# A change to a kernel

A Trainium2 kernel in raw Bass. Each change is traced through the code before it is run; then its result is given, and at the end why.

## The inputs

The reference program's inputs, by name, type and shape:

~~~text
L0_attn_x: float32 [4, 512, 128]
L0_attn_qkv_w: float32 [384, 128]
L0_attn_qkv_b: float32 [384]
L0_attn_proj_w: float32 [128, 128]
L0_attn_proj_b: float32 [128]
L0_attn_rel_emb: float32 [16, 199, 8]
L0_ffn_gate_w: float32 [8, 128]
L0_ffn_w1: float32 [8, 128, 352]
L0_ffn_w2: float32 [8, 352, 128]
L0_ffn_w3: float32 [8, 128, 352]
L0_ffn_sw1: float32 [128, 192]
L0_ffn_sw2: float32 [192, 128]
L0_ffn_sw3: float32 [128, 192]
~~~

## The kernel

This version passes the check below. Parts that the changes do not touch are left out, as marked.

~~~python
from contextlib import ExitStack
import concourse.bass as bass
from concourse import mybir
ALU = mybir.AluOpType
ACT = mybir.ActivationFunctionType
AX = mybir.AxisListType.X
F32 = mybir.dt.float32
F32R = mybir.dt.float32r
BF16 = mybir.dt.bfloat16
P = 128
B, N, D = 4, 512, 128
NT = N // P
E, EH, SH = 8, 352, 192
EPS = 1e-5
H, HD = 16, 8
NJ = H // 4
REACH = 99
NREL = 2 * REACH + 1
RW = NREL + 1
WIN = P + 2 * (REACH + 1)
OFF = P - (REACH + 1)
NEG = -1e8
QW = 232
QL = 32
QP = QL + NREL + QL + 1
ROW = H * QP
QS = P * (ROW + 1)
SCALE = float(1.0 / (8.0 ** 0.5))
def chunks(width):
    return [(c, min(P, width - c)) for c in range(0, width, P)]
EC, SC = chunks(EH), chunks(SH)
XC = [SC] + [EC] * E
UNITS = [(x, c) for x in range(E + 1) for c in range(len(XC[x]))]
NU = len(UNITS)
QT_CHUNKS = [[t for t in (qt - 1, qt, qt + 1) if 0 <= t < NT] for qt in range(NT)]
def head_steps():
    steps = []
    for n in range(NT * H + H):
        if n < NT * H:
            steps += [("dot", n), ("score", n)]
        if 0 <= n - 2 < NT * H:
            steps += [("turn", n - 2), ("exp", n - 2)]
        m = n - 3
        if 0 <= m < NT * H:
            steps.append(("pv", m))
            if m % H == H - 1:
                steps.append(("keep", m // H))
        if m >= H:
            qt = m // H - 1
            steps += {0: [("back", qt)], 2: [("norm", qt)], 4: [("oT", qt)], 6: [("proj", qt), ("add", qt)]}.get(m % H, [])
    return steps
STEPS = head_steps()
TURNED = [s for s in STEPS if s[0] in ("turn", "back", "oT", "proj")]
def slot(kind, n):
    return 4 + TURNED.index((kind, n)) % 3
class Count:
    def __init__(self, sem, *pers):
        self.sem, self.pers = sem, pers
    def wait_before(self, eng, b):
        k, turn = b
        eng.wait_ge(self.sem, turn * self.pers[k] + B * sum(self.pers[:k]))
    def wait(self, eng, b, n):
        k, turn = b
        eng.wait_ge(self.sem, turn * self.pers[k] + (B * sum(self.pers[:k]) + n))
def macaron_kernel(nc, x_d, gate_d, w1_d, w2_d, w3_d, sw1_d, sw2_d, sw3_d, wq_d, wk_d, wv_d, bq_d, bk_d, bv_d,
                   wp_d, bp_d, rel_d, ident_d, part_d, tri_d, out_d, scratch, qk_d, v_d):
    with ExitStack() as ctx:
        def sb(name, shape, dt=F32):
            return ctx.enter_context(nc.sbuf_tensor(name, shape, dt))
        def count(name, *pers):
            return Count(ctx.enter_context(nc.semaphore(name)), *pers)
        def sem(name):
            return ctx.enter_context(nc.semaphore(name))
        bank = ctx.enter_context(nc.psum_tensor("bank", [P, 8, 512], F32))
        w1 = sb("w1", [P, E, EH]); w3 = sb("w3", [P, E, EH]); w2 = sb("w2", [P, E, len(EC), D])
        sw1 = sb("sw1", [P, SH]); sw3 = sb("sw3", [P, SH]); sw2 = sb("sw2", [P, len(SC), D])
        gate = sb("gate", [P, E])
        wq = sb("wq", [P, NJ, P]); wk = sb("wk", [P, NJ, P]); wv = sb("wv", [P, D]); wp = sb("wp", [P, D])
        bq = sb("bq", [P, NJ]); bk = sb("bk", [P, NJ]); bks = sb("bks", [P, NJ]); bv = sb("bv", [P, D]); bp = sb("bp", [P, D])
# ... lines 80 to 83 left out
        mhalf = sb("mhalf", [P, NT])
        x = sb("x", [P, B * NT, D])
        stats = sb("stats", [P, NT, 6]); mv = sb("mv", [P, NT, 2]); ve = sb("ve", [P, NT]); rstd = sb("rstd", [P, NT])
        xn = sb("xn", [P, NT, D]); xnT = sb("xnT", [P, N])
        gmax = sb("gmax", [P, NT]); gl = sb("gl", [P, NT, E]); gp = sb("gp", [P, NT, E]); gsum = sb("gsum", [P, NT])
        ginv = sb("ginv", [P, NT]); above = sb("above", [P, NT, E, E]); level = sb("level", [P, NT, E, E])
        rank = sb("rank", [P, NT, E]); comb = sb("comb", [P, NT, E])
        th = sb("th", [P, 2, N]); hs = sb("hs", [P, 2, N]); gT = sb("gT", [P, 2, len(EC), N]); acc = sb("acc", [P, NT, D])
        hi = sb("hi", [P, 2, N], F32R); lo = sb("lo", [P, 2, N])
        qk = sb("qk", [P, 2 * NJ, N], F32R); v = sb("v", [P, NT, H, HD + 1])
        NR = 2 * NJ
        band = sb("band", [P, NR * 4 * 2 * QP])
        rl = band[:].rearrange("p (n g t r) -> p n g t r", n=NR, g=4, t=2)
        skew = band[:, 0:2 * H * WIN].rearrange("p (a h w) -> p a h w", a=2, h=H)
        sc = sb("sc", [P, 3, 3 * P]); smax = sb("smax", [P, 4])
        pT = sb("pT", [P, 2, 3 * P])
        oT = sb("oT", [P, N]); orec = sb("orec", [P, H]); on = sb("on", [P, 2, H, HD]); onT = sb("onT", [P, 2, P]); xb = sb("xb", [P, NT, D])
        s_g0 = sem("s_g0"); s_wsh = sem("s_wsh"); s_w = sem("s_w"); s_wffn = sem("s_wffn"); s_x = sem("s_x"); s_cst = sem("s_cst"); s_fill = sem("s_fill"); s_rel = sem("s_rel")
        paced = sem("paced")
        s_stats = count("s_stats", 2 * NT, NT); s_mv = count("s_mv", 2 * NT, NT); s_ve = count("s_ve", 2, 1)
        s_rstd = count("s_rstd", 2, 1); s_xn = count("s_xn", 2, 1); s_tr = count("s_tr", 2, 1); s_xnT = count("s_xnT", 2, 1)
        s_gate = count("s_gate", 1, 1); s_gl = count("s_gl", 2, 2); s_gp = count("s_gp", 1, 1); s_gv = count("s_gv", 8, 8)
        s_comb = count("s_comb", 1, 1)
        s_h = count("s_h", NU, NU); s_th = count("s_th", NU, NU); s_hs = count("s_hs", NU, NU); s_g = count("s_g", NU, NU)
        s_y = count("s_y", E + 1, E + 1); s_acc = count("s_acc", E + 1, E + 1)
        s_v = count("s_v", 1); s_vb = count("s_vb", 1)
        s_p = count("s_p", 2 * NJ); s_hi = count("s_hi", 2 * NJ); s_lo = count("s_lo", 2 * NJ); s_qk = count("s_qk", 2 * NJ)
        s_r = count("s_r", NR); s_rl = [count(f"s_rl{i}", NR // 2) for i in range(2)]
        s_rw = [count(f"s_rw{i}", 32 * NR // 2, 0) for i in range(2)]
        s_qkvw = count("s_qkvw", 32, 0); s_flushed = sem("s_flushed"); s_band = sem("s_band")
        s_tile = [count(f"s_tile{i}", 0, 32) for i in range(NT)]
        s_sk = [count(f"s_sk{i}", 0, 64 * NT // 2) for i in range(2)]
        NH = NT * H
# ... lines 117 to 120 left out
        block = ctx.enter_context(nc.Block())
        def hold(eng):
            eng.sem_inc(paced, 1)
        def xt(b, t):
            return x[:, bass.ds(b[1] * NT + t, 1), :].rearrange("p a d -> p (a d)")
        def scores_window(qt):
            return (REACH + 1 if qt == 0 else 0), (WIN - (REACH + 1) if qt == NT - 1 else WIN)
        @block.sync
        def _(sp):
            for k in range(B):
                sp.dma_start(x[:, k * NT:(k + 1) * NT, :], x_d[k].rearrange("(t p) d -> p t d", p=P)).then_inc(s_x, 16)
                if k == 0:
                    for dst, src in ((ident, ident_d), (gate, gate_d), (tri, tri_d)):
                        sp.dma_start(dst[:], src).then_inc(s_g0, 16)
                    sp.dma_start(sw1[:], sw1_d).then_inc(s_wsh, 16)
                    sp.dma_start(sw3[:], sw3_d).then_inc(s_wsh, 16)
                    for c, (r, m) in enumerate(SC):
                        sp.dma_start(sw2[0:m, c, :], sw2_d[r:r + m, :]).then_inc(s_wsh, 16)
            sp.dma_start(w1[:], w1_d.rearrange("e d h -> d e h")).then_inc(s_wffn, 16)
            sp.dma_start(w3[:], w3_d.rearrange("e d h -> d e h")).then_inc(s_wffn, 16)
            for c, (r, m) in enumerate(EC):
                sp.dma_start(w2[0:m, :, c, :], w2_d[:, r:r + m, :].rearrange("e p d -> p e d")).then_inc(s_wffn, 16)
            for dst, src in ((wq, wq_d), (wk, wk_d), (wv, wv_d), (wp, wp_d), (bq, bq_d), (bk, bk_d), (bv, bv_d), (bp, bp_d),
                             (part, part_d), (rel, rel_d)):
                sp.dma_start(dst[:], src).then_inc(s_w, 16)
            sp.sem_inc(s_flushed, 1)
            with sp.Fori(0, B) as turn:
                b = (0, turn)
                s_vb.wait(sp, b, 1)
                hold(sp)
                s_qk.wait(sp, b, 2 * NJ)
                hold(sp)
                sp.dma_start(qk_d[bass.ds(turn, 1)].rearrange("a p f -> (a p) f"),
                             qk[:].bitcast(F32).rearrange("p j n -> p (j n)")).then_inc(s_qkvw.sem, 16)
                sp.dma_start(v_d[bass.ds(turn, 1)].rearrange("a p f -> (a p) f"),
                             v[:].rearrange("p t h d -> p (t h d)")).then_inc(s_qkvw.sem, 16)
                for n in range(NR):
                    pair, j = divmod(n, NJ)
                    s_rl[n % 2].wait(sp, b, n // 2 + 1)
                    hold(sp)
                    for i in range(2):
                        dst = bass.AP(scratch.tensor, scratch.offset + turn * QS + ((2 * pair + i) * NT * QS + 4 * j * QP),
                                      [[ROW + 1, P], [QP, 4], [1, QP - 1]])
                        sp.dma_start(dst, rl[:, n, :, i, 0:QP - 1]).then_inc(s_rw[n % 2].sem, 16)
                for i in range(2):
                    s_rw[i].wait(sp, b, 32 * NR // 2)
                    hold(sp)
                s_qkvw.wait(sp, b, 32)
                hold(sp)
                sp.sem_inc(s_flushed, 1)
            sp.wait_ge(s_band, 1)
            with sp.Fori(0, B) as turn:
                b = (1, turn)
                def load_tile(turn, t):
                    sp.dma_start(qk[:, :, t * P:(t + 1) * P].bitcast(F32),
                                 qk_d[bass.ds(turn, 1)].rearrange("a p (j n) -> (a p) j n", n=N)[:, :, t * P:(t + 1) * P])\
                        .then_inc(s_tile[t].sem, 16)
                    sp.dma_start(v[:, t].rearrange("p h d -> p (h d)"),
                                 v_d[bass.ds(turn, 1)].rearrange("a p (t f) -> (a p) t f", t=NT)[:, t, :])\
                        .then_inc(s_tile[t].sem, 16)
                s_tr.wait_before(sp, b)
                hold(sp)
                for qt in range(NT):
# ... lines 184 to 189 left out
                    for a in range(4):
                        src = bass.AP(scratch.tensor, scratch.offset + turn * (NT * QS) + (qt * QS + 32 * a * (ROW + 1) + QL - 1),
                                      [[ROW, 32], [QP, H], [1, QW]])
                        sp.dma_start(skew[32 * a:32 * a + 32, qt % 2, :, 32 * a:32 * a + QW], src).then_inc(s_sk[qt % 2].sem, 16)
            sp.wait_ge(s_out, 16 * B)
        @block.gpsimd
        def _(pool):
            nc.gpsimd.memset(mhalf[:], -0.5).then_inc(s_cst, 1)
            pool.wait_ge(s_cst, 1)
            def rsqrt(b, l):
                s_ve.wait(pool, b, l + 1)
                nc.gpsimd.tensor_tensor(rstd[:], ve[:], mhalf[:], ALU.pow).then_inc(s_rstd.sem, 1)
            with pool.Fori(0, B) as turn:
                b = (0, turn)
                rsqrt(b, 0)
                rsqrt(b, 1)
            pool.wait_ge(s_flushed, B + 1)
            nc.gpsimd.memset(band[:, 0:2 * H * WIN], NEG).then_inc(s_band, 1)
            with pool.Fori(0, B) as turn:
                b = (1, turn)
                rsqrt(b, 0)
        @block.vector
        def _(dve):
            def layernorm(b, l):
                if l == 1:
                    s_acc.wait(dve, b, E + 1)
                    hold(dve)
                if b[0] == 1:
                    s_x2.wait(dve, b, NT)
                    hold(dve)
                for t in range(NT):
                    nc.vector.bn_stats(stats[:, t, :], xt(b, t)).then_inc(s_stats.sem, 1)
                s_stats.wait(dve, b, l * NT + NT)
                hold(dve)
                for t in range(NT):
                    nc.vector.bn_aggr(mv[:, t, :], stats[:, t, :]).then_inc(s_mv.sem, 1)
                s_mv.wait(dve, b, l * NT + NT)
                nc.vector.tensor_scalar(ve[:], mv[:, :, 1], EPS, None, ALU.add).then_inc(s_ve.sem, 1)
                s_rstd.wait(dve, b, l + 1)
                hold(dve)
                for t in range(NT):
                    ins = nc.vector.tensor_scalar(xn[:, t, :], xt(b, t), mv[:, t, 0:1],
                                                  rstd[:, t:t + 1], ALU.subtract, ALU.mult)
                ins.then_inc(s_xn.sem, 1)
            def gating(b):
                def step(ins, n):
                    ins.then_inc(s_gv.sem, 1)
                    s_gv.wait(dve, b, n)
                logits = bank[:, 7, 0:NT * E].rearrange("p (t e) -> p t e", e=E)
                s_gate.wait(dve, b, 1)
                nc.vector.tensor_reduce(gmax[:], logits, AX, ALU.max).then_inc(s_gl.sem, 1)
                s_gl.wait(dve, b, 1)
                nc.vector.tensor_tensor(gl[:], logits, gmax[:].unsqueeze(2).broadcast_to([P, NT, E]),
                                        ALU.subtract).then_inc(s_gl.sem, 1)
                s_gp.wait(dve, b, 1)
                other = gp[:].unsqueeze(2).broadcast_to([P, NT, E, E])
                own = gp[:].unsqueeze(3).broadcast_to([P, NT, E, E])
                step(nc.vector.tensor_tensor(above[:], other, own, ALU.is_gt), 1)
                step(nc.vector.tensor_tensor(level[:], other, own, ALU.is_ge), 2)
                step(nc.vector.tensor_tensor(level[:], level[:], tri[:].unsqueeze(1).broadcast_to([P, NT, E, E]),
                                             ALU.mult), 3)
                step(nc.vector.tensor_tensor(above[:], above[:], level[:], ALU.max), 4)
                nc.vector.tensor_reduce(rank[:], above[:], AX, ALU.add).then_inc(s_gv.sem, 1)
                nc.vector.tensor_reduce(gsum[:], gp[:], AX, ALU.add).then_inc(s_gv.sem, 1)
                s_gv.wait(dve, b, 6)
                nc.vector.reciprocal(ginv[:], gsum[:]).then_inc(s_gv.sem, 1)
                nc.vector.scalar_tensor_tensor(comb[:], rank[:], 1.5, gp[:], ALU.is_lt, ALU.mult).then_inc(s_gv.sem, 1)
                s_gv.wait(dve, b, 8)
                nc.vector.scalar_tensor_tensor(comb[:], comb[:], 0.25, ginv[:].unsqueeze(2).broadcast_to([P, NT, E]),
                                               ALU.mult, ALU.mult).then_inc(s_comb.sem, 1)
            def hidden(b, u):
                xi, c = UNITS[u]
                m = XC[xi][c][1]
                n = u
                s_th.wait(dve, b, n + 1)
                nc.vector.scalar_tensor_tensor(hs[0:m, u % 2, :], th[0:m, u % 2, :], 1.0, bank[0:m, u % 2, :],
                                               ALU.add, ALU.mult).then_inc(s_hs.sem, 1)
                s_hs.wait(dve, b, n + 1)
                nc.vector.tensor_tensor(gT[0:m, xi % 2, c, :], hs[0:m, u % 2, :], bank[0:m, 2 + u % 2, :],
                                        ALU.mult).then_inc(s_g.sem, 1)
            def gather(b, xi):
                n = xi
                s_y.wait(dve, b, n + 1)
                hold(dve)
                if xi == 1:
                    s_comb.wait(dve, b, 1)
                    hold(dve)
                if xi:
                    s_acc.wait(dve, b, n)
                    hold(dve)
                for t in range(NT):
                    w = comb[:, t, xi - 1:xi] if xi else 0.25
                    before = acc[:, t, :] if xi else xt(b, t)
                    after = acc[:, t, :] if xi < E else xt(b, t)
                    ins = nc.vector.scalar_tensor_tensor(after, bank[:, 4 + xi % 2, t * D:(t + 1) * D], w, before,
                                                         ALU.mult, ALU.add)
                ins.then_inc(s_acc.sem, 1)
            def ffn(b):
                layernorm(b, 0)
                gating(b)
                u = 0
                for xi in range(E + 1):
                    for c in range(len(XC[xi])):
                        hidden(b, u)
                        u += 1
                    if xi:
                        gather(b, xi - 1)
                gather(b, E)
            def split(b, i):
                wide = bank[:, 4 + i % 2, :]
                bias = (bq if i < NJ else bk)[:, i % NJ:i % NJ + 1]
                s_hi.wait(dve, b, i + 1)
                whole = part[:, 2:3] if i < NJ else part[:, 5:6]
                nc.vector.tensor_scalar(lo[:, i % 2, :], wide, bias, whole, ALU.add, ALU.mult).then_inc(s_lo.sem, 1)
                s_lo.wait(dve, b, i + 1)
                keep = part[:, 0:1] if i < NJ else part[:, 3:4]
                nc.vector.scalar_tensor_tensor(qk[:, i, :], hi[:, i % 2, :].bitcast(F32), keep, lo[:, i % 2, :], ALU.mult, ALU.add).then_inc(s_qk.sem, 1)
            def relative(b, n):
                s_r.wait(dve, b, n + 1)
                src = bank[:, 4 * (n % 2):4 * (n % 2) + 4, 0:2 * RW].rearrange("p g (t r) -> p g t r", t=2)[:, :, :, 0:NREL]
                nc.vector.tensor_copy(rl[:, n, :, :, QL:QL + NREL], src).then_inc(s_rl[n % 2].sem, 1)
            def scores(b, n):
                qt, h = divmod(n, H)
                lo_c, hi_c = scores_window(qt)
                s_s.wait(dve, b, n + 1)
                hold(dve)
                if h == 0:
                    s_sk[qt % 2].wait(dve, b, 64 * (qt // 2 + 1))
                    hold(dve)
                if n >= 3:
                    s_t.wait(dve, b, n - 2)
                    hold(dve)
                nc.vector.tensor_tensor_reduce(sc[:, n % 3, OFF + lo_c:OFF + hi_c], bank[:, n % 4, lo_c:hi_c],
                                               skew[:, qt % 2, h, lo_c:hi_c], 1.0, -3e38, ALU.add, ALU.max,
                                               smax[:, n % 4:n % 4 + 1]).then_inc(s_sc.sem, 1)
                s_sc.wait(dve, b, n + 1)
                nc.vector.tensor_scalar(sc[:, n % 3, OFF + lo_c:OFF + hi_c], sc[:, n % 3, OFF + lo_c:OFF + hi_c],
                                        smax[:, n % 4:n % 4 + 1], None, ALU.subtract).then_inc(s_low.sem, 1)
            def normalize(b, qt):
                o = bank[:, slot("back", qt), :].rearrange("p (h d) -> p h d", h=H)
                s_back.wait(dve, b, qt + 1)
                nc.vector.reciprocal(orec[:], o[:, :, HD]).then_inc(s_orec.sem, 1)
                s_orec.wait(dve, b, qt + 1)
                nc.vector.tensor_tensor(on[:, qt % 2], o[:, :, 0:HD], orec[:].unsqueeze(2).broadcast_to([P, H, HD]),
                                        ALU.mult).then_inc(s_on.sem, 1)
            def project(b, qt):
                s_y2.wait(dve, b, qt + 1)
                hold(dve)
                nc.vector.tensor_tensor(xt(b, qt), bank[:, slot("proj", qt), 0:D],
                                        xb[:, qt, :], ALU.add).then_inc(s_x2.sem, 1)
            nc.vector.memset(v[:], 1.0).then_inc(s_fill, 1)
            nc.vector.memset(sc[:], NEG).then_inc(s_fill, 1)
            for n in range(NR):
                nc.vector.memset(rl[:, n, :, :, 0:QL], NEG).then_inc(s_fill, 1)
                nc.vector.memset(rl[:, n, :, :, QL + NREL:QP], NEG).then_inc(s_fill, 1)
            dve.wait_ge(s_fill, 2 + 2 * NR)
            dve.wait_ge(s_w, 16 * 10)
            nc.vector.tensor_copy(rel_hi[:], rel[:]).then_inc(s_rel, 1)
            nc.vector.tensor_scalar(bks[:], bk[:], SCALE, None, ALU.mult).then_inc(s_rel, 1)
            dve.wait_ge(s_rel, 1)
            fl = "p j r -> p (j r)"
            nc.vector.tensor_scalar(rel[:], rel[:], part[:, 4:5], None, ALU.mult).then_inc(s_rel, 1)
            dve.wait_ge(s_rel, 3)
            nc.vector.scalar_tensor_tensor(relr[:].rearrange(fl), rel_hi[:].bitcast(F32).rearrange(fl), part[:, 3:4],
                                           rel[:].rearrange(fl), ALU.mult, ALU.add).then_inc(s_rel, 1)
            dve.wait_ge(s_x, 16 * B)
            with dve.Fori(0, B) as turn:
                b = (0, turn)
# ... lines 358 to 362 left out
                nc.vector.tensor_tensor(v[:, :, :, 0:HD],
                                        bank[:, 7, :].rearrange("p (t h d) -> p t h d", t=NT, h=H),
                                        bv[:].rearrange("p (h d) -> p h d", h=H).unsqueeze(1).broadcast_to([P, NT, H, HD]),
                                        ALU.add).then_inc(s_vb.sem, 1)
                for i in range(2 * NJ):
                    split(b, i)
# ... lines 369 to 385 left out
        def _(act):
            def flip(b, l):
                s_tr.wait(act, b, l + 1)
                nc.scalar.copy(xnT[:], bank[:, 6, :]).then_inc(s_xnT.sem, 1)
            def ffn(b):
                flip(b, 0)
                s_gl.wait(act, b, 2)
                nc.scalar.activation(gp[:], gl[:], ACT.Exp).then_inc(s_gp.sem, 1)
                for u, (xi, c) in enumerate(UNITS):
                    m = XC[xi][c][1]
                    n = u
                    s_h.wait(act, b, n + 1)
                    if u >= 2:
                        s_hs.wait(act, b, n - 1)
                    nc.scalar.activation(th[0:m, u % 2, :], bank[0:m, u % 2, :], ACT.Tanh, scale=0.5).then_inc(s_th.sem, 1)
            with act.Fori(0, B) as turn:
                b = (0, turn)
                ffn(b)
                flip(b, 1)
                act.wait_ge(s_w, 16 * 10)
                act.wait_ge(s_rel, 2)
                for i in range(2 * NJ):
                    s_p.wait(act, b, i + 1)
                    if i >= 2:
                        s_qk.wait(act, b, i - 1)
                    if i < NJ:
                        nc.scalar.activation(hi[:, i % 2, :], bank[:, 4 + i % 2, :], ACT.Identity,
                                             bias=bq[:, i % NJ:i % NJ + 1]).then_inc(s_hi.sem, 1)
                    else:
                        nc.scalar.activation(hi[:, i % 2, :], bank[:, 4 + i % 2, :], ACT.Identity, scale=SCALE,
                                             bias=bks[:, i % NJ:i % NJ + 1]).then_inc(s_hi.sem, 1)
                for n in range(1, NR, 2):
                    s_r.wait(act, b, n + 1)
                    src = bank[:, 4 * (n % 2):4 * (n % 2) + 4, 0:2 * RW].rearrange("p g (t r) -> p g t r", t=2)[:, :, :, 0:NREL]
                    nc.scalar.copy(rl[:, n, :, :, QL:QL + NREL], src).then_inc(s_rl[n % 2].sem, 1)
            with act.Fori(0, B) as turn:
                b = (1, turn)
                for kind, n in STEPS:
                    if kind == "exp":
                        qt = n // H
                        w = len(QT_CHUNKS[qt]) * P
                        s_t.wait(act, b, n + 1)
                        if n >= 2:
                            s_pv.wait(act, b, n - 1)
                        nc.scalar.activation(pT[:, n % 2, 0:w], bank[:, slot("turn", n), 0:w], ACT.Exp).then_inc(s_pT.sem, 1)
                    if kind == "keep":
                        s_pv.wait(act, b, (n + 1) * H)
                        if n >= 1:
                            s_back.wait(act, b, n)
                        nc.scalar.copy(oT[:], bank[:, 7, :]).then_inc(s_keep.sem, 1)
                    if kind == "oT":
                        s_ot.wait(act, b, n + 1)
                        if n >= 2:
                            s_y2.wait(act, b, n - 1)
                        nc.scalar.copy(onT[:, n % 2, :], bank[:, slot("oT", n), 0:P]).then_inc(s_onT.sem, 1)
                ffn(b)
                s_acc.wait(act, b, E + 1)
                hold(act)
                act.dma_start(out_d[bass.ds(turn, 1)].rearrange("a (t p) d -> p (a t) d", p=P),
                             x[:, bass.ds(turn * NT, NT), :]).then_inc(s_out, 16)
        @block.tensor
        def _(pe):
            pe.wait_ge(s_g0, 16 * 3)
            mm = nc.tensor.matmul
            def flip(b, l):
                s_xn.wait(pe, b, l + 1)
                for t in range(NT):
                    ins = nc.tensor.transpose(bank[:, 6, t * P:(t + 1) * P], xn[:, t, :], ident[:])
                ins.then_inc(s_tr.sem, 1)
                s_xnT.wait(pe, b, l + 1)
            def up(b, u):
                xi, c = UNITS[u]
                r, m = XC[xi][c]
                if u >= 2:
                    s_g.wait(pe, b, u - 1)
                a, g3 = (w1[:, xi - 1, r:r + m], w3[:, xi - 1, r:r + m]) if xi else (sw1[:, r:r + m], sw3[:, r:r + m])
                mm(bank[0:m, u % 2, :], a, xnT[:], start=True, stop=True)
                mm(bank[0:m, 2 + u % 2, :], g3, xnT[:], start=True, stop=True).then_inc(s_h.sem, 1)
            def down(b, xi):
                n = xi
                last = sum(len(XC[i]) for i in range(xi + 1))
                s_g.wait(pe, b, last)
                if xi >= 2:
                    s_acc.wait(pe, b, n - 1)
                for t in range(NT):
                    for c, (r, m) in enumerate(XC[xi]):
                        w = w2[0:m, xi - 1, c, :] if xi else sw2[0:m, c, :]
                        ins = mm(bank[:, 4 + xi % 2, t * D:(t + 1) * D], gT[0:m, xi % 2, c, t * P:(t + 1) * P], w,
                                 start=(c == 0), stop=(c == len(XC[xi]) - 1))
                ins.then_inc(s_y.sem, 1)
            def ffn(b):
                flip(b, 0)
                for t in range(NT):
                    ins = mm(bank[:, 7, t * E:(t + 1) * E], xnT[:, t * P:(t + 1) * P], gate[:], start=True, stop=True)
                ins.then_inc(s_gate.sem, 1)
                pe.wait_ge(s_wsh, 16 * 4)
                u = 0
                for xi in range(E + 1):
                    for c in range(len(XC[xi])):
                        if u == len(SC):
                            pe.wait_ge(s_wffn, 16 * 5)
                        up(b, u)
                        u += 1
                    if xi:
                        down(b, xi - 1)
                down(b, E)
            with pe.Fori(0, B) as turn:
                b = (0, turn)
                ffn(b)
                flip(b, 1)
                pe.wait_ge(s_w, 16 * 10)
                pe.wait_ge(s_rel, 4)
                for t in range(NT):
                    ins = mm(bank[:, 7, t * D:(t + 1) * D], xnT[:, t * P:(t + 1) * P], wv[:], start=True, stop=True)
                ins.then_inc(s_v.sem, 1)
                for i in range(2 * NJ):
                    if i >= 2:
                        s_lo.wait(pe, b, i - 1)
                    w = (wq if i < NJ else wk)[:, i % NJ, :]
                    mm(bank[:, 4 + i % 2, :], w, xnT[:], start=True, stop=True).then_inc(s_p.sem, 1)
                for n in range(NR):
                    pair, j = divmod(n, NJ)
                    if n == 0:
                        s_qk.wait(pe, b, 2 * NJ)
                    if n == 1:
                        s_vb.wait(pe, b, 1)
                    if n >= 2:
                        s_rl[n % 2].wait(pe, b, n // 2)
                    for i in range(2):
                        for g in range(4):
                            r = slice(32 * g, 32 * g + 32)
                            q4 = qk[r, j, 2 * pair + i:N:4]
                            ins = mm(bank[:, 4 * (n % 2) + g, i * RW:(i + 1) * RW], q4, relr[r, j, :], start=True, stop=True)
                    ins.then_inc(s_r.sem, 1)
                for i in range(2):
                    s_rl[i].wait(pe, b, NR // 2)
                    hold(pe)
            with pe.Fori(0, B) as turn:
                b = (1, turn)
                def free_slot(kind, n):
                    i = TURNED.index((kind, n))
                    if i >= 3:
                        was, m = TURNED[i - 3]
                        {"turn": s_pT, "back": s_on, "oT": s_onT, "proj": s_x2}[was].wait(pe, b, m + 1)
                for kind, n in STEPS:
                    qt, h = divmod(n, H)
                    if kind == "dot":
# ... lines 533 to 536 left out
                        if n >= 4:
                            s_sc.wait(pe, b, n - 3)
                        if h == 0:
                            for t in QT_CHUNKS[qt]:
                                s_tile[t].wait(pe, b, 32)
                                hold(pe)
                        ins = mm(bank[:, n % 4, lo_c:hi_c], qk[r, j, qt * P:(qt + 1) * P], qk[r, NJ + j, k0 + lo_c:k0 + hi_c],
                                 start=True, stop=True)
                        ins.then_inc(s_s.sem, 1)
                    if kind == "turn":
                        tiles = QT_CHUNKS[qt]
                        first = tiles[0] - qt + 1
                        out = bank[:, slot("turn", n), 0:len(tiles) * P]
# ... lines 550 to 583 left out
_OUTS = [((B, N, D), "float32")]
def kernel(**inputs):
# ... lines 586 to 590 left out
    def copies(w):
        w = w.reshape(NJ, 4, 1, HD, -1)
        return _np.broadcast_to(w, (NJ, 4, 4, HD, w.shape[-1])).reshape(NJ, P, -1)
# ... lines 594 to 598 left out
        for at, low in ((0, c % 2), (3, c // 2)):
# ... lines 600 to 602 left out
    arrays = {
# ... lines 604 to 606 left out
        "bq": copies(bqkv[0])[:, :, 0].T, "bk": copies(bqkv[1])[:, :, 0].T, "bv": _np.tile(bqkv[2], (P, 1)),
        "wp": a["attn_proj_w"].T, "bp": _np.tile(a["attn_proj_b"], (P, 1)),
# ... lines 609 to 615 left out
    args = [nc.dram_tensor(f"in_{k}", v.shape, _mybir.dt.from_np(v.dtype), kind="ExternalInput").ap() for k, v in by_name.items()]
    for i, (shape, dtype) in enumerate(_OUTS):
        args.append(nc.dram_tensor(f"out_{i}", shape, _mybir.dt.from_np(_np.dtype(dtype)), kind="ExternalOutput").ap())
    scratch = nc.dram_tensor("scratch", (B * NT * QS,), _mybir.dt.float32, kind="Internal").ap()
    qk = nc.dram_tensor("qk_rows", (B, P, 2 * NJ * N), _mybir.dt.float32, kind="Internal").ap()
    v = nc.dram_tensor("v_rows", (B, P, NT * H * (HD + 1)), _mybir.dt.float32, kind="Internal").ap()
# ... lines 622 to 625 left out
~~~

## The check

Each version is built for the chip and then run in the instruction-level simulator with its race detector on. The run must end, and the outputs must be finite and agree with the reference within bounds. A version can fail by a data race, a semaphore race, a deadlock, NaN or inf, wrong values, a read of memory that it has not written, or a refusal by the build. The simulator fills memory that was never written with NaN and refuses most reads of bytes that still belong to an earlier tile. The race detector takes semaphore waits and drains, with what follows from them, as order. Queue order serves between TensorE's matmuls and transposes, except in the row-tile case below; on another engine it does not order a compute instruction's write after an earlier compute instruction's read, whatever the distance. It also counts as data races, when nothing orders them, two engines on one PSUM bank and 32-partition quadrant, reads included; two matmuls from different row tiles of one tiling mode into one bank and quadrant; and two Pool instructions in which different Q7 cores both read or both write the same 16 partitions, the cores being counted from each operand's start partition. A wait on an engine's compute instruction covers its earlier compute instructions. Most reads of SBUF or PSUM bytes last written under another tensor's name are refused, padding included.

## Change 1, to the kernel above

~~~diff
--- before.py
+++ after.py
@@ -32,6 +32,11 @@
 XC = [SC] + [EC] * E
 UNITS = [(x, c) for x in range(E + 1) for c in range(len(XC[x]))]
 NU = len(UNITS)
+WUP = SH + E * EH
+WUP_AT = [0] + [SH + e * EH for e in range(E)]
+WUP_PARTS = [(0, SH)] + [(SH + i * 2 * EH, SH + (i + 1) * 2 * EH) for i in range(E // 2)]
+H_BANKS = [(0, 2), (1, 3), (6, 7)]
+NSLOT = 5
 QT_CHUNKS = [[t for t in (qt - 1, qt, qt + 1) if 0 <= t < NT] for qt in range(NT)]
 def head_steps():
     steps = []
@@ -72,8 +77,9 @@
         def sem(name):
             return ctx.enter_context(nc.semaphore(name))
         bank = ctx.enter_context(nc.psum_tensor("bank", [P, 8, 512], F32))
-        w1 = sb("w1", [P, E, EH]); w3 = sb("w3", [P, E, EH]); w2 = sb("w2", [P, E, len(EC), D])
-        sw1 = sb("sw1", [P, SH]); sw3 = sb("sw3", [P, SH]); sw2 = sb("sw2", [P, len(SC), D])
+        w1_hi = sb("w1_hi", [P, WUP], F32R); w1_lo = sb("w1_lo", [P, WUP], F32R)
+        w3_hi = sb("w3_hi", [P, WUP], F32R); w3_lo = sb("w3_lo", [P, WUP], F32R)
+        w2 = sb("w2", [P, E, len(EC), D]); sw2 = sb("sw2", [P, len(SC), D])
         gate = sb("gate", [P, E])
         wq = sb("wq", [P, NJ, P]); wk = sb("wk", [P, NJ, P]); wv = sb("wv", [P, D]); wp = sb("wp", [P, D])
         bq = sb("bq", [P, NJ]); bk = sb("bk", [P, NJ]); bks = sb("bks", [P, NJ]); bv = sb("bv", [P, D]); bp = sb("bp", [P, D])
@@ -84,7 +90,7 @@
         mhalf = sb("mhalf", [P, NT])
         x = sb("x", [P, B * NT, D])
         stats = sb("stats", [P, NT, 6]); mv = sb("mv", [P, NT, 2]); ve = sb("ve", [P, NT]); rstd = sb("rstd", [P, NT])
-        xn = sb("xn", [P, NT, D]); xnT = sb("xnT", [P, N])
+        xn = sb("xn", [P, NT, D]); xnT = sb("xnT", [P, N]); xhi = sb("xhi", [P, N], F32R); xlo = sb("xlo", [P, N], F32R)
         gmax = sb("gmax", [P, NT]); gl = sb("gl", [P, NT, E]); gp = sb("gp", [P, NT, E]); gsum = sb("gsum", [P, NT])
         ginv = sb("ginv", [P, NT]); above = sb("above", [P, NT, E, E]); level = sb("level", [P, NT, E, E])
         rank = sb("rank", [P, NT, E]); comb = sb("comb", [P, NT, E])
@@ -92,16 +98,17 @@
         hi = sb("hi", [P, 2, N], F32R); lo = sb("lo", [P, 2, N])
         qk = sb("qk", [P, 2 * NJ, N], F32R); v = sb("v", [P, NT, H, HD + 1])
         NR = 2 * NJ
-        band = sb("band", [P, NR * 4 * 2 * QP])
-        rl = band[:].rearrange("p (n g t r) -> p n g t r", n=NR, g=4, t=2)
+        band = sb("band", [P, max(NSLOT * 4 * 2 * QP, 2 * H * WIN)])
+        rl = band[:, 0:NSLOT * 4 * 2 * QP].rearrange("p (n g t r) -> p n g t r", n=NSLOT, g=4, t=2)
+        w1 = band[:, 0:WUP]; w3 = band[:, WUP:2 * WUP]
         skew = band[:, 0:2 * H * WIN].rearrange("p (a h w) -> p a h w", a=2, h=H)
         sc = sb("sc", [P, 3, 3 * P]); smax = sb("smax", [P, 4])
         pT = sb("pT", [P, 2, 3 * P])
         oT = sb("oT", [P, N]); orec = sb("orec", [P, H]); on = sb("on", [P, 2, H, HD]); onT = sb("onT", [P, 2, P]); xb = sb("xb", [P, NT, D])
-        s_g0 = sem("s_g0"); s_wsh = sem("s_wsh"); s_w = sem("s_w"); s_wffn = sem("s_wffn"); s_x = sem("s_x"); s_cst = sem("s_cst"); s_fill = sem("s_fill"); s_rel = sem("s_rel")
+        s_g0 = sem("s_g0"); s_wsh = sem("s_wsh"); s_w = sem("s_w"); s_wup = sem("s_wup"); s_wdown = sem("s_wdown"); s_whi = sem("s_whi"); s_w1lo = sem("s_w1lo"); s_w3lo = sem("s_w3lo"); s_x = sem("s_x"); s_cst = sem("s_cst"); s_fill = sem("s_fill"); s_rel = sem("s_rel")
         paced = sem("paced")
         s_stats = count("s_stats", 2 * NT, NT); s_mv = count("s_mv", 2 * NT, NT); s_ve = count("s_ve", 2, 1)
-        s_rstd = count("s_rstd", 2, 1); s_xn = count("s_xn", 2, 1); s_tr = count("s_tr", 2, 1); s_xnT = count("s_xnT", 2, 1)
+        s_rstd = count("s_rstd", 2, 1); s_xn = count("s_xn", 2, 1); s_tr = count("s_tr", 2, 1); s_xnT = count("s_xnT", 2, 1); s_xhi = count("s_xhi", 1, 1); s_xlo = count("s_xlo", 1, 1)
         s_gate = count("s_gate", 1, 1); s_gl = count("s_gl", 2, 2); s_gp = count("s_gp", 1, 1); s_gv = count("s_gv", 8, 8)
         s_comb = count("s_comb", 1, 1)
         s_h = count("s_h", NU, NU); s_th = count("s_th", NU, NU); s_hs = count("s_hs", NU, NU); s_g = count("s_g", NU, NU)
@@ -109,7 +116,7 @@
         s_v = count("s_v", 1); s_vb = count("s_vb", 1)
         s_p = count("s_p", 2 * NJ); s_hi = count("s_hi", 2 * NJ); s_lo = count("s_lo", 2 * NJ); s_qk = count("s_qk", 2 * NJ)
         s_r = count("s_r", NR); s_rl = [count(f"s_rl{i}", NR // 2) for i in range(2)]
-        s_rw = [count(f"s_rw{i}", 32 * NR // 2, 0) for i in range(2)]
+        s_rw = [count(f"s_rw{i}", 32 * len(range(i, NR, NSLOT)), 0) for i in range(NSLOT)]
         s_qkvw = count("s_qkvw", 32, 0); s_flushed = sem("s_flushed"); s_band = sem("s_band")
         s_tile = [count(f"s_tile{i}", 0, 32) for i in range(NT)]
         s_sk = [count(f"s_sk{i}", 0, 64 * NT // 2) for i in range(2)]
@@ -127,33 +134,29 @@
             return (REACH + 1 if qt == 0 else 0), (WIN - (REACH + 1) if qt == NT - 1 else WIN)
         @block.sync
         def _(sp):
-            for k in range(B):
+            def load_x(k):
                 sp.dma_start(x[:, k * NT:(k + 1) * NT, :], x_d[k].rearrange("(t p) d -> p t d", p=P)).then_inc(s_x, 16)
+            for k in range(1):
+                load_x(k)
                 if k == 0:
                     for dst, src in ((ident, ident_d), (gate, gate_d), (tri, tri_d)):
                         sp.dma_start(dst[:], src).then_inc(s_g0, 16)
-                    sp.dma_start(sw1[:], sw1_d).then_inc(s_wsh, 16)
-                    sp.dma_start(sw3[:], sw3_d).then_inc(s_wsh, 16)
+                    sp.dma_start(w1[:, 0:SH], sw1_d).then_inc(s_wsh, 16)
+                    sp.dma_start(w3[:, 0:SH], sw3_d).then_inc(s_wsh, 16)
                     for c, (r, m) in enumerate(SC):
                         sp.dma_start(sw2[0:m, c, :], sw2_d[r:r + m, :]).then_inc(s_wsh, 16)
-            sp.dma_start(w1[:], w1_d.rearrange("e d h -> d e h")).then_inc(s_wffn, 16)
-            sp.dma_start(w3[:], w3_d.rearrange("e d h -> d e h")).then_inc(s_wffn, 16)
+            for dst, src in ((w1, w1_d), (w3, w3_d)):
+                sp.dma_start(dst[:, SH:].rearrange("p (e h) -> p e h", e=E), src.rearrange("e d h -> d e h")).then_inc(s_wup, 16)
             for c, (r, m) in enumerate(EC):
-                sp.dma_start(w2[0:m, :, c, :], w2_d[:, r:r + m, :].rearrange("e p d -> p e d")).then_inc(s_wffn, 16)
+                sp.dma_start(w2[0:m, :, c, :], w2_d[:, r:r + m, :].rearrange("e p d -> p e d")).then_inc(s_wdown, 16)
             for dst, src in ((wq, wq_d), (wk, wk_d), (wv, wv_d), (wp, wp_d), (bq, bq_d), (bk, bk_d), (bv, bv_d), (bp, bp_d),
                              (part, part_d), (rel, rel_d)):
                 sp.dma_start(dst[:], src).then_inc(s_w, 16)
+            for k in range(1, B):
+                load_x(k)
             sp.sem_inc(s_flushed, 1)
             with sp.Fori(0, B) as turn:
                 b = (0, turn)
-                s_vb.wait(sp, b, 1)
-                hold(sp)
-                s_qk.wait(sp, b, 2 * NJ)
-                hold(sp)
-                sp.dma_start(qk_d[bass.ds(turn, 1)].rearrange("a p f -> (a p) f"),
-                             qk[:].bitcast(F32).rearrange("p j n -> p (j n)")).then_inc(s_qkvw.sem, 16)
-                sp.dma_start(v_d[bass.ds(turn, 1)].rearrange("a p f -> (a p) f"),
-                             v[:].rearrange("p t h d -> p (t h d)")).then_inc(s_qkvw.sem, 16)
                 for n in range(NR):
                     pair, j = divmod(n, NJ)
                     s_rl[n % 2].wait(sp, b, n // 2 + 1)
@@ -161,9 +164,18 @@
                     for i in range(2):
                         dst = bass.AP(scratch.tensor, scratch.offset + turn * QS + ((2 * pair + i) * NT * QS + 4 * j * QP),
                                       [[ROW + 1, P], [QP, 4], [1, QP - 1]])
-                        sp.dma_start(dst, rl[:, n, :, i, 0:QP - 1]).then_inc(s_rw[n % 2].sem, 16)
-                for i in range(2):
-                    s_rw[i].wait(sp, b, 32 * NR // 2)
+                        sp.dma_start(dst, rl[:, n % NSLOT, :, i, 0:QP - 1]).then_inc(s_rw[n % NSLOT].sem, 16)
+                    if n == NR - NSLOT - 1:
+                        s_vb.wait(sp, b, 1)
+                        hold(sp)
+                        s_qk.wait(sp, b, 2 * NJ)
+                        hold(sp)
+                        sp.dma_start(qk_d[bass.ds(turn, 1)].rearrange("a p f -> (a p) f"),
+                                     qk[:].bitcast(F32).rearrange("p j n -> p (j n)")).then_inc(s_qkvw.sem, 16)
+                        sp.dma_start(v_d[bass.ds(turn, 1)].rearrange("a p f -> (a p) f"),
+                                     v[:].rearrange("p t h d -> p (t h d)")).then_inc(s_qkvw.sem, 16)
+                for i in range(NSLOT):
+                    s_rw[i].wait(sp, b, s_rw[i].pers[0])
                     hold(sp)
                 s_qkvw.wait(sp, b, 32)
                 hold(sp)
@@ -196,6 +208,10 @@
         def _(pool):
             nc.gpsimd.memset(mhalf[:], -0.5).then_inc(s_cst, 1)
             pool.wait_ge(s_cst, 1)
+            for k, (c0, c1) in enumerate(WUP_PARTS):
+                pool.wait_ge(s_whi, 2 * k + 2)
+                nc.gpsimd.tensor_tensor(w3_lo[:, c0:c1], w3[:, c0:c1], w3_hi[:, c0:c1].bitcast(F32),
+                                        ALU.subtract).then_inc(s_w3lo, 1)
             def rsqrt(b, l):
                 s_ve.wait(pool, b, l + 1)
                 nc.gpsimd.tensor_tensor(rstd[:], ve[:], mhalf[:], ALU.pow).then_inc(s_rstd.sem, 1)
@@ -257,15 +273,21 @@
                 s_gv.wait(dve, b, 8)
                 nc.vector.scalar_tensor_tensor(comb[:], comb[:], 0.25, ginv[:].unsqueeze(2).broadcast_to([P, NT, E]),
                                                ALU.mult, ALU.mult).then_inc(s_comb.sem, 1)
+            def low_part(b):
+                s_xnT.wait(dve, b, 1)
+                hold(dve)
+                s_xhi.wait(dve, b, 1)
+                nc.vector.tensor_tensor(xlo[:], xnT[:], xhi[:].bitcast(F32), ALU.subtract).then_inc(s_xlo.sem, 1)
             def hidden(b, u):
                 xi, c = UNITS[u]
                 m = XC[xi][c][1]
                 n = u
                 s_th.wait(dve, b, n + 1)
-                nc.vector.scalar_tensor_tensor(hs[0:m, u % 2, :], th[0:m, u % 2, :], 1.0, bank[0:m, u % 2, :],
+                h1, h3 = H_BANKS[u % 3]
+                nc.vector.scalar_tensor_tensor(hs[0:m, u % 2, :], th[0:m, u % 2, :], 1.0, bank[0:m, h1, :],
                                                ALU.add, ALU.mult).then_inc(s_hs.sem, 1)
                 s_hs.wait(dve, b, n + 1)
-                nc.vector.tensor_tensor(gT[0:m, xi % 2, c, :], hs[0:m, u % 2, :], bank[0:m, 2 + u % 2, :],
+                nc.vector.tensor_tensor(gT[0:m, xi % 2, c, :], hs[0:m, u % 2, :], bank[0:m, h3, :],
                                         ALU.mult).then_inc(s_g.sem, 1)
             def gather(b, xi):
                 n = xi
@@ -286,14 +308,13 @@
                 ins.then_inc(s_acc.sem, 1)
             def ffn(b):
                 layernorm(b, 0)
+                low_part(b)
                 gating(b)
-                u = 0
-                for xi in range(E + 1):
-                    for c in range(len(XC[xi])):
-                        hidden(b, u)
-                        u += 1
-                    if xi:
-                        gather(b, xi - 1)
+                for u, (xi, c) in enumerate(UNITS):
+                    hidden(b, u)
+                    if c == 0 and xi >= 2:
+                        gather(b, xi - 2)
+                gather(b, E - 1)
                 gather(b, E)
             def split(b, i):
                 wide = bank[:, 4 + i % 2, :]
@@ -306,8 +327,11 @@
                 nc.vector.scalar_tensor_tensor(qk[:, i, :], hi[:, i % 2, :].bitcast(F32), keep, lo[:, i % 2, :], ALU.mult, ALU.add).then_inc(s_qk.sem, 1)
             def relative(b, n):
                 s_r.wait(dve, b, n + 1)
+                if n >= NSLOT:
+                    hold(dve)
+                    s_rw[n % NSLOT].wait(dve, b, 32)
                 src = bank[:, 4 * (n % 2):4 * (n % 2) + 4, 0:2 * RW].rearrange("p g (t r) -> p g t r", t=2)[:, :, :, 0:NREL]
-                nc.vector.tensor_copy(rl[:, n, :, :, QL:QL + NREL], src).then_inc(s_rl[n % 2].sem, 1)
+                nc.vector.tensor_copy(rl[:, n % NSLOT, :, :, QL:QL + NREL], src).then_inc(s_rl[n % 2].sem, 1)
             def scores(b, n):
                 qt, h = divmod(n, H)
                 lo_c, hi_c = scores_window(qt)
@@ -339,10 +363,16 @@
                                         xb[:, qt, :], ALU.add).then_inc(s_x2.sem, 1)
             nc.vector.memset(v[:], 1.0).then_inc(s_fill, 1)
             nc.vector.memset(sc[:], NEG).then_inc(s_fill, 1)
-            for n in range(NR):
+            for k, (c0, c1) in enumerate(WUP_PARTS):
+                dve.wait_ge(s_whi, 2 * k + 1)
+                nc.vector.tensor_tensor(w1_lo[:, c0:c1], w1[:, c0:c1], w1_hi[:, c0:c1].bitcast(F32),
+                                        ALU.subtract).then_inc(s_w1lo, 1)
+            dve.wait_ge(s_w1lo, len(WUP_PARTS))
+            dve.wait_ge(s_w3lo, len(WUP_PARTS))
+            for n in range(NSLOT):
                 nc.vector.memset(rl[:, n, :, :, 0:QL], NEG).then_inc(s_fill, 1)
                 nc.vector.memset(rl[:, n, :, :, QL + NREL:QP], NEG).then_inc(s_fill, 1)
-            dve.wait_ge(s_fill, 2 + 2 * NR)
+            dve.wait_ge(s_fill, 2 + 2 * NSLOT)
             dve.wait_ge(s_w, 16 * 10)
             nc.vector.tensor_copy(rel_hi[:], rel[:]).then_inc(s_rel, 1)
             nc.vector.tensor_scalar(bks[:], bk[:], SCALE, None, ALU.mult).then_inc(s_rel, 1)
@@ -387,8 +417,15 @@
             def flip(b, l):
                 s_tr.wait(act, b, l + 1)
                 nc.scalar.copy(xnT[:], bank[:, 6, :]).then_inc(s_xnT.sem, 1)
+            for k, (c0, c1) in enumerate(WUP_PARTS):
+                if k < 2:
+                    act.wait_ge(*((s_wup, 16 * 2) if k else (s_wsh, 16 * 4)))
+                for whole, first in ((w1, w1_hi), (w3, w3_hi)):
+                    nc.scalar.copy(first[:, c0:c1], whole[:, c0:c1]).then_inc(s_whi, 1)
             def ffn(b):
                 flip(b, 0)
+                s_xnT.wait(act, b, 1)
+                nc.scalar.copy(xhi[:], xnT[:]).then_inc(s_xhi.sem, 1)
                 s_gl.wait(act, b, 2)
                 nc.scalar.activation(gp[:], gl[:], ACT.Exp).then_inc(s_gp.sem, 1)
                 for u, (xi, c) in enumerate(UNITS):
@@ -397,7 +434,7 @@
                     s_h.wait(act, b, n + 1)
                     if u >= 2:
                         s_hs.wait(act, b, n - 1)
-                    nc.scalar.activation(th[0:m, u % 2, :], bank[0:m, u % 2, :], ACT.Tanh, scale=0.5).then_inc(s_th.sem, 1)
+                    nc.scalar.activation(th[0:m, u % 2, :], bank[0:m, H_BANKS[u % 3][0], :], ACT.Tanh, scale=0.5).then_inc(s_th.sem, 1)
             with act.Fori(0, B) as turn:
                 b = (0, turn)
                 ffn(b)
@@ -415,9 +452,11 @@
                         nc.scalar.activation(hi[:, i % 2, :], bank[:, 4 + i % 2, :], ACT.Identity, scale=SCALE,
                                              bias=bks[:, i % NJ:i % NJ + 1]).then_inc(s_hi.sem, 1)
                 for n in range(1, NR, 2):
+                    if n >= NSLOT:
+                        s_rw[n % NSLOT].wait(act, b, 32)
                     s_r.wait(act, b, n + 1)
                     src = bank[:, 4 * (n % 2):4 * (n % 2) + 4, 0:2 * RW].rearrange("p g (t r) -> p g t r", t=2)[:, :, :, 0:NREL]
-                    nc.scalar.copy(rl[:, n, :, :, QL:QL + NREL], src).then_inc(s_rl[n % 2].sem, 1)
+                    nc.scalar.copy(rl[:, n % NSLOT, :, :, QL:QL + NREL], src).then_inc(s_rl[n % 2].sem, 1)
             with act.Fori(0, B) as turn:
                 b = (1, turn)
                 for kind, n in STEPS:
@@ -456,39 +495,46 @@
             def up(b, u):
                 xi, c = UNITS[u]
                 r, m = XC[xi][c]
-                if u >= 2:
-                    s_g.wait(pe, b, u - 1)
-                a, g3 = (w1[:, xi - 1, r:r + m], w3[:, xi - 1, r:r + m]) if xi else (sw1[:, r:r + m], sw3[:, r:r + m])
-                mm(bank[0:m, u % 2, :], a, xnT[:], start=True, stop=True)
-                mm(bank[0:m, 2 + u % 2, :], g3, xnT[:], start=True, stop=True).then_inc(s_h.sem, 1)
-            def down(b, xi):
-                n = xi
-                last = sum(len(XC[i]) for i in range(xi + 1))
-                s_g.wait(pe, b, last)
-                if xi >= 2:
-                    s_acc.wait(pe, b, n - 1)
-                for t in range(NT):
+                cols = slice(WUP_AT[xi] + r, WUP_AT[xi] + r + m)
+                if u >= 3:
+                    s_g.wait(pe, b, u - 2)
+                if u == 2:
+                    s_gl.wait(pe, b, 2)
+                for at, hi_w, lo_w in zip(H_BANKS[u % 3], (w1_hi, w3_hi), (w1_lo, w3_lo)):
+                    mm(bank[0:m, at, :], hi_w[:, cols], xhi[:], start=True, stop=False)
+                    mm(bank[0:m, at, :], hi_w[:, cols], xlo[:], start=False, stop=False)
+                    ins = mm(bank[0:m, at, :], lo_w[:, cols], xhi[:], start=False, stop=True)
+                ins.then_inc(s_h.sem, 1)
+            def down(b, xi, tiles):
+                if 0 in tiles:
+                    s_g.wait(pe, b, sum(len(XC[i]) for i in range(xi + 1)))
+                    if xi >= 2:
+                        s_acc.wait(pe, b, xi - 1)
+                for t in tiles:
                     for c, (r, m) in enumerate(XC[xi]):
                         w = w2[0:m, xi - 1, c, :] if xi else sw2[0:m, c, :]
                         ins = mm(bank[:, 4 + xi % 2, t * D:(t + 1) * D], gT[0:m, xi % 2, c, t * P:(t + 1) * P], w,
                                  start=(c == 0), stop=(c == len(XC[xi]) - 1))
-                ins.then_inc(s_y.sem, 1)
+                if NT - 1 in tiles:
+                    ins.then_inc(s_y.sem, 1)
             def ffn(b):
                 flip(b, 0)
                 for t in range(NT):
                     ins = mm(bank[:, 7, t * E:(t + 1) * E], xnT[:, t * P:(t + 1) * P], gate[:], start=True, stop=True)
                 ins.then_inc(s_gate.sem, 1)
-                pe.wait_ge(s_wsh, 16 * 4)
-                u = 0
-                for xi in range(E + 1):
-                    for c in range(len(XC[xi])):
-                        if u == len(SC):
-                            pe.wait_ge(s_wffn, 16 * 5)
-                        up(b, u)
-                        u += 1
-                    if xi:
-                        down(b, xi - 1)
-                down(b, E)
+                s_xlo.wait(pe, b, 1)
+                for u, (xi, c) in enumerate(UNITS):
+                    if u == 0:
+                        pe.wait_ge(s_w1lo, 1)
+                        pe.wait_ge(s_w3lo, 1)
+                    if u == len(SC):
+                        pe.wait_ge(s_w1lo, len(WUP_PARTS))
+                        pe.wait_ge(s_w3lo, len(WUP_PARTS))
+                        pe.wait_ge(s_wdown, 16 * 3)
+                    up(b, u)
+                    if xi and c:
+                        down(b, xi - 1, range((c - 1) * NT // 2, c * NT // 2))
+                down(b, E, range(NT))
             with pe.Fori(0, B) as turn:
                 b = (0, turn)
                 ffn(b)
~~~

### Trace

1. Hunks in order.
 - Constants: `WUP` = 192+8·352 = 3008; `WUP_PARTS` = (0,192) and four parts of 704; `H_BANKS` = (0,2),(1,3),(6,7); `NSLOT` = 5.
 - Buffers: `w1`, `w3`, `sw1`, `sw3` give way to F32R `w1_hi/lo`, `w3_hi/lo`; `xhi`, `xlo` are added; `band` shrinks, and `w1`, `w3` become views of it.
 - Semaphores: `s_wup`, `s_wdown`, `s_whi`, `s_w1lo`, `s_w3lo`, `s_xhi`, `s_xlo`; `s_rw` becomes five.
 - Sync: loads reordered; `qk_d`/`v_d` stores moved to n = 2; `rl` slot n % 5.
 - Pool: `w3_lo`. Vector: `w1_lo`, `low_part`, banks in `hidden`, a later `gather`, `relative` waits on `s_rw`, fewer memsets.
 - Scalar: hi copies, `xhi`, tanh bank, `s_rw` waits.
 - Tensor: three F32R products in `up`, `down` in halves.

2. Space. Weights: 4·3008·4 = 48128 B against 24064 B before; `xhi`, `xlo` add 4096; `band` goes from 8·8·264·4 = 67584 to 10560·4 = 42240. Net +2816 B. Printed tensors plus the left-out ones, sized from their uses (`ident`, `part`, `tri`, `rel`, `rel_hi`, `relr`, about 2600 elements), total near 50700 elements, 198 KiB. The Trainium skill's SBUF page gives about 208 KiB usable, so some 10 KiB stay free. `band` holds 2·WUP = 6016, `rl` 10560 and `skew` 2·16·328 = 10496 elements. All fit.

3. Weight split. Can a copy read before its load lands? Scalar waits `(s_wsh, 16 * 4)` at k=0: sw1, sw3 and two sw2 DMAs make 64, the full sum. At k=1 it waits 32 on `s_wup`, two DMAs. Copies go w1 then w3, so `s_whi` is 2k+1 after w1 part k and 2k+2 after w3 part k. Vector waits 2k+1, Pool 2k+2; each reads a hi part already complete. `w3_lo` has SBUF operands only, legal on Pool, and each core stays on its own partitions. One engine feeds each of `s_whi`, `s_w1lo`, `s_w3lo`, so no wait can be met by a different set of increments.

4. Band reuse. Do the `rl` memsets land on weights still being read? Vector first waits `s_w1lo` and `s_w3lo` to 5. The last Pool subtract follows `s_whi` ≥ 10, which covers every Scalar copy; Vector's own reads are covered by `s_w1lo`. All views belong to one tensor, so no foreign name is read. `dve.wait_ge(s_fill, 2 + 2 * NSLOT)` is 12, matching 2+10 memsets. Startup has no cycle: Scalar waits only for DMAs, and Sync issues all loads, x 1..3 included, without a wait; Vector's `s_x` wait of 64 is reachable.

5. xhi/xlo. Scalar writes `xnT`, waits on it, writes `xhi`; Vector waits both and writes `xlo`; Tensor waits `s_xlo`. Overwriting: the next `xhi` copy follows `s_tr`, whose transposes come after all `up` matmuls, and `xlo` follows `s_xhi`. Scalar's read of `xnT` before `flip(b, 1)` writes it is a same-engine write after read, which queue order would not cover. The chain `s_xhi` → Vector → `s_xn` → Tensor → `s_tr` → Scalar orders it. `Count` is (1,1) against one increment per trip.

6. Banks. Trip u=0 uses 0,2; u=1 uses 1,3; u=2 uses 6,7. Bank 6 was read by the `xnT` copy, and Tensor waited `s_xnT`. Bank 7 was read by both gating instructions, and `s_gl.wait(pe, b, 2)` stands at u=2. u=3 waits `s_g` ≥ 1, unit 0 done, its tanh read included through `s_th`. Last trip u=25 uses 1,3 and waits 23, covering unit 22. Afterwards `flip(b, 1)` writes bank 6 after `s_xn`, behind every Vector hidden step. The v product into bank 7 is later still. In phase 2, the last `down(b, E)` waits all 26 `s_g`, so next turn's `dot` and bank 7 use find no open reader from `hidden`. Slots 4 and 5, last read by `gather`, are reused by `turn`, which needs score results that Vector produces after those gathers.

7. `hs` has two slots but `up` now runs three ahead. Previously `up(u)` waited for unit u-2 whole; now for u-3. Can `hs(u)` overwrite what the multiply of u-2 reads? Before the multiply of u-1, Vector waits `s_hs` ≥ u. That increment belongs to `hs(u-1)`, issued after the multiply of u-2, and a wait on a compute instruction covers earlier compute instructions of the engine. `hs(u)` follows that wait. For `th`, Scalar waits `s_hs` ≥ u-1, the reader of th(u-2). Two slots suffice.

8. `gT` and `down`. For xi=1, c=1 runs tiles 0,1 and c=2 tiles 2,3 of `down(0)`; `s_y` rises only with tile 3. `gT[xi % 2]` is rewritten by unit (xi,0), whose `s_h` comes after the second half of `down(xi-2)`. Each bank 4/5 tile group closes before the next start flag, and the interleaved `up` matmuls use other banks, so no partial sum loses its bits.

9. Deadlock in the new order. Middle trip xi=4: Tensor's `down(3)` needs `s_g` = 11 and `s_acc` ≥ 2, gather 1. Vector runs gather 1 after hidden(3,0); it needs `s_y` ≥ 2, issued while xi=2. `up(4,0)` is unit 11, needing `s_g` ≥ 9, unit 8 = (3,0). No edge points forward. End: `down(7)` needs gather 5, `down(8)` gather 6, which follows hidden(8,0); gathers 7 and 8 close the sequence, nine `s_acc` in all.

10. Five `rl` slots. `s_rw` per turn: 64,64,64,32,32. n=5 (Scalar) waits slot 0, n=6 (Vector) slot 1, n=7 (Scalar) slot 2, each at turn·64+32: both DMAs of the slot's first use. The second pair is issued only after `s_rl` for the new write, so it cannot help fill the count; this respects the DMA page's warning about two in-flight DMAs on one semaphore. The two DMAs of one n share a semaphore but are awaited only together. Sync at n=2 waits `s_vb` and `s_qk`, already due before any relative copy, so its n=0,1,2 DMAs go out first and no cycle arises. Cross-turn reuse of slots, `qk` and `v`: the Vector guard lies in left-out lines; Sync still waits all five `s_rw` and `s_qkvw` before `s_flushed`, whose starting increment fits a per-turn wait there. A guard built on the old two `s_rw` would not cover all five slots; the printed lines do not show which it is.

11. Values and legality. hi·hi + hi·lo + lo·hi omits only lo·lo, far below fp32-level tolerance. Both matmul operands are F32R, written as F32R by their producers; N=512, m of 128, 96 or 64 starting at partition 0. Start on the first and stop on the third product of each bank is a sound group. `WUP_AT[xi] + r` gives 0/128 for the shared expert and 192+352e+r otherwise, matching the load layout.

12. Weighing. No printed line yields a fault. The riskiest new access is bank 7 at u=2 beside the gating reads, closed by `s_gl.wait(pe, b, 2)`; the `hs` reuse closes by the `s_hs` wait. The remaining doubt is the unseen cross-turn guard on `rl` and the space margin. The forecast is that the version passes.

Verdict before the run: it passes the check (chance of passing: 82 in 100).

### Result

The version passed the check.

## Why change 1 passed

A near version failed with a data race:

~~~text
PsumBankConflict: PSUM bank conflict (core 0): DVE READ(bank) and the earlier Activation READ(bank) both use PSUM bank 6, partitions 0-31, and nothing orders them: the earlier instruction is Activation instruction #12 and engine DVE is only synchronized with Activation instructions through #11.
Prior Instruction I-1885 : ACT TensorCopy wait:S[s_tr]>=R[Activation_tmp_1880] out=[dt.float32@xnT_set:[[512, 128], [1, 512]]] in=[dt.float32@bank_set+3072:[[4096, 128], [1, 512]]]  update:S[s_xnT]++1
[cut]
~~~

From that version to this one:

~~~diff
--- before.py
+++ after.py
@@ -275,6 +275,8 @@
                                                ALU.mult, ALU.mult).then_inc(s_comb.sem, 1)
             def low_part(b):
+                s_xnT.wait(dve, b, 1)
+                hold(dve)
                 s_xhi.wait(dve, b, 1)
-                nc.vector.tensor_tensor(xlo[:], bank[:, 6, :], xhi[:].bitcast(F32), ALU.subtract).then_inc(s_xlo.sem, 1)
+                nc.vector.tensor_tensor(xlo[:], xnT[:], xhi[:].bitcast(F32), ALU.subtract).then_inc(s_xlo.sem, 1)
             def hidden(b, u):
                 xi, c = UNITS[u]
@@ -422,7 +424,7 @@
                     nc.scalar.copy(first[:, c0:c1], whole[:, c0:c1]).then_inc(s_whi, 1)
             def ffn(b):
-                s_tr.wait(act, b, 1)
-                nc.scalar.copy(xhi[:], bank[:, 6, :]).then_inc(s_xhi.sem, 1)
                 flip(b, 0)
+                s_xnT.wait(act, b, 1)
+                nc.scalar.copy(xhi[:], xnT[:]).then_inc(s_xhi.sem, 1)
                 s_gl.wait(act, b, 2)
                 nc.scalar.activation(gp[:], gl[:], ACT.Exp).then_inc(s_gp.sem, 1)
~~~

The place most likely to break is bank 6 just after the transposes.

In the near version Scalar reads it twice: `nc.scalar.copy(xhi[:], bank[:, 6, :])`, then the `xnT` copy inside `flip(b, 0)`. Vector waited only `s_xhi.wait(dve, b, 1)`, which the first copy raises, and then read `bank[:, 6, :]` itself. The message fits: the prior instruction is I-1885, the copy into `xnT`, Activation #12, while Vector is synchronized only through #11, likely the `xhi` copy.

The check's text makes two engines on one bank and quadrant a race, reads included. The Trainium skill's PSUM page agrees, with Scalar-read against Vector-read raising the error on 20 of 20 executes.

Here bank 6 has one reader at that point, `nc.scalar.copy(xnT[:], bank[:, 6, :])`. Both `nc.scalar.copy(xhi[:], xnT[:])` and Vector's subtract take `xnT[:]` from SBUF. `s_xnT.wait(act, b, 1)` and `s_xnT.wait(dve, b, 1)` order those reads after the write, and `s_xhi.wait(dve, b, 1)` orders the `xhi` read.

Tensor's later write to bank 6 at u=2 follows `s_xnT.wait(pe, b, l + 1)`. Bank 7 is held by `s_gl.wait(pe, b, 2)`. A run without either wait was not run.

The trace in hindsight. The forecast was right. Step 5, with the first lines of step 6, decided it: Vector waits both semaphores, and bank 6 is read by the `xnT` copy before Tensor reuses it. Neither says that the danger was a second reader of bank 6 on another engine, and step 12 ranked bank 7 as riskiest instead, so the real risk was closed only in part.



Step 2 sized left-out tensors from their uses, and step 11 judged the omitted lo·lo term against bounds that are not printed. Step 10 left the cross-turn guard on `rl`, `qk` and `v` open because its lines are left out. The pass settles all three for the build and simulator, and nothing about the chip.

To carry over. When a change adds a second consumer of a PSUM bank on another engine, check that the wait covers the other engine's last read of that bank, not just the instruction that produced the needed operand; reading an SBUF copy instead removes the conflict.
